# A change to a kernel

A Trainium2 kernel in Tile. Each change is traced through the code before it is run; then its result is given, and at the end why.

## The inputs

The reference program's inputs, by name, type and shape:

~~~text
x: float32 [1, 4096, 512]
ctx_1024: float32 [1, 3202, 512]
itok_BxS2_4_31999: int32 [1, 3202]
ctxb_2048x64: float32 [1, 3202, 64]
L0_xattn_A: float32 [64, 64]
L0_xattn_Bmat: float32 [512, 64]
L0_xattn_Cmat: float32 [64, 512]
L0_xattn_W_in: float32 [512, 512]
L0_xattn_b_in: float32 [512]
L0_xattn_W_qkv: float32 [1536, 512]
L0_xattn_b_qkv: float32 [1536]
L0_xattn_W_o: float32 [512, 512]
L0_xattn_b_o: float32 [512]
L0_xattn_W_prog: float32 [512, 64]
L0_xattn_b_prog: float32 [512]
L0_xattn_g1: float32 [512]
L0_xattn_beta1: float32 [512]
L0_xattn_g2: float32 [512]
L0_xattn_beta2: float32 [512]
~~~

## The kernel

This version passes the check below. Parts that the changes do not touch are left out, as marked.

~~~python
from contextlib import ExitStack
import concourse.bass as bass
import concourse.tile as tile
from concourse import mybir
from concourse.masks import make_identity
from concourse._compat import with_exitstack
F32 = mybir.dt.float32
BF16 = mybir.dt.bfloat16
I32 = mybir.dt.int32
AF = mybir.ActivationFunctionType
ALU = mybir.AluOpType
AX = mybir.AxisListType
PSUM = bass.MemoryType.PSUM
DRAM = bass.MemoryType.DRAM
T, S2, H, NH, HD, NS = 4096, 3202, 512, 8, 64, 64
P = 128
NC = H // P
NCH = 26
CK = 124
NDC = NCH // 2
GC = 4
QB = 512
NQB = T // QB
NT = QB // P
QU = QB // 2
LAG = 3
EPS = 1e-5
L = 16
WARM = 8
NCK = T // L // 2
TOL = 2.0**-21
def keys(c):
    return CK if c < GC else CK - 1
def key0(c):
    return c * (CK - 1) + min(c, GC)
@with_exitstack
def xattn_ssm_kernel(
    ctx: ExitStack,
    tc: tile.TileContext,
    x: bass.AP,
    ctx_in: bass.AP,
    ctxb: bass.AP,
    at: bass.AP,
    bmat: bass.AP,
    cmat: bass.AP,
    w_in: bass.AP,
    b_in: bass.AP,
    wqkv_t: bass.AP,
    b_qkv: bass.AP,
    wo_t: bass.AP,
    b_o: bass.AP,
    wprog_t: bass.AP,
    b_prog: bass.AP,
    g1: bass.AP,
    beta1: bass.AP,
    g2: bass.AP,
    beta2: bass.AP,
    out: bass.AP,
):
    nc = tc.nc
    dram = ctx.enter_context(tc.tile_pool(name="dram", bufs=1, space=DRAM))
    x1d = dram.tile([T, H], F32, name="x1d")
    kd = dram.tile([NC, NDC, P, 2 * CK], F32, name="kd")
    vd = dram.tile([NC, NDC, CK, 2, P], F32, name="vd")
    const = ctx.enter_context(tc.tile_pool(name="const", bufs=1))
    u = const.tile([P, L, NCK], F32, name="u")
    ident = const.tile([P, P], F32, name="ident")
    make_identity(nc, ident)
    ones = const.tile([P, HD], F32, name="ones")
    nc.vector.memset(ones, 1.0)
    neg_half = const.tile([P, 1], F32, name="neg_half")
    nc.gpsimd.memset(neg_half, -0.5)
    g1s = const.tile([P, NC], F32, name="g1s")
    be1s = const.tile([P, NC], F32, name="be1s")
# ... lines 75 to 82 stand in the diff
    modb = const.tile([P, H], F32, name="modb")
    a_t = const.tile([P, P], F32, name="a_t")
    nc.vector.memset(a_t, 0.0)
    actx = ctx.enter_context(ExitStack())
    kv = actx.enter_context(tc.tile_pool(name="kv", bufs=1))
# ... lines 88 to 108 stand in the diff
            return xh
        return scaled if later else scaled()
    def transposes(pool, tag, xh, n, name):
        tp = pool.tile([P, NC, P], F32, tag=tag, name=f"tp_{name}")
        for c in range(NC):
            nc.tensor.transpose(
# ... lines 115 to 296 stand in the diff
            xn = xnp.tile([P, NC, QU], F32, tag="xn", name=f"xn_{Q}_{half}")
            xns.append(xn)
            for t in range(NT // 2):
                r = Q * QB + half * QU + t * P
                xt = xp_.tile([P, H], F32, tag="x", name=f"x_{r}", bufs=3)
                nc.sync.dma_start(xt, x[r : r + P, :])
                yield False
                scaled = normalize(xt, P, f"x{r}", later=True)
                yield False
                yield False
                xh = scaled()
                yield False
                tp = transposes(ps_m, "m", xh, P, f"x{r}")
                yield True
                nc.scalar.copy(xn[:, :, t * P : (t + 1) * P], tp)
                yield False
                yield False
        for hp in range(NC):
            pq = ps_m.tile([P, 512], F32, tag="m", name=f"pq_{Q}_{hp}")
            for half in range(2):
                for i in range(NC):
                    nc.tensor.matmul(
                        pq[:, half * QU : (half + 1) * QU],
                        wq[:, i, hp * P : (hp + 1) * P],
                        xns[half][:, i, :],
                        start=(i == 0),
                        stop=(i == NC - 1),
                    )
            yield True
            t = qp.tile([P, QB], F32, tag="q", name=f"q_{Q}_{hp}")
            nc.scalar.activation(
                t, pq, AF.Identity, bias=bias[:, hp : hp + 1], scale=HD**-0.5
# ... lines 329 to 334 stand in the diff
        for b in range(2):
            for a in range(2):
                r = slice(a * HD, (a + 1) * HD)
                nc.tensor.matmul(
                    s[:n, a, b, :],
                    kts[(*w["at"][:2], c)][r, b * n : (b + 1) * n],
                    q[r],
                    start=True,
                    stop=True,
                )
        t = sp_.tile([CK, 2, 2, QU], F32, tag="s", name=f"p_{w['name']}_{c}")
        w["s"][c] = t
        w["ps"] = s
        nc.scalar.copy(t[:n], s[:n])
    def running(w, c):
        n, s = keys(2 * c), w["ps"]
        if c == 0:
            w["top"] = w["s"][0]
            return
        before = w["top"]
        if c == 1:
            w["top"] = accp.tile([CK, 2, 2, QU], F32, tag="top", name=f"top_{w['name']}")
        nc.vector.tensor_tensor(w["top"][:n], s[:n], before[:n], ALU.max)
    def maximum(w):
        m = small.tile([P, 2, 2], F32, tag="m", name=f"m_{w['name']}")
        tps = []
        for t in range(2):
            tp = ps_m.tile([P, 2, 2, CK], F32, tag="m", name=f"tt_{w['name']}_{t}")
            tps.append(tp)
            for a in range(2):
                for b in range(2):
                    nc.tensor.transpose(
                        tp[:, a, b, :],
                        w["top"][:, a, b, t * P : (t + 1) * P],
                        ident[:CK, :CK],
                    )
        yield
        for t in range(2):
            nc.vector.tensor_reduce(
                m[:, t, :], tps[t].rearrange("p a b k -> p a (b k)"), AX.X, ALU.max
            )
        yield
        mb = ps_b.tile([P, 2, QU], F32, tag="b", name=f"mb_{w['name']}")
        w["mb"] = mb
        for t in range(2):
            for a in range(2):
                nc.tensor.transpose(
                    mb[:CK, a, t * P : (t + 1) * P],
                    m[:, t, a : a + 1].to_broadcast([P, CK]),
                    ident,
                )
    def subtract(w, c):
        n, t = keys(2 * c), w["s"][c]
        nc.vector.tensor_tensor(
            t[:n],
            t[:n],
            w["mb"][:n].unsqueeze(2).to_broadcast([n, 2, 2, QU]),
            ALU.subtract,
        )
    def weights(w, c):
        n, t = keys(2 * c), w["s"][c]
        nc.scalar.activation(t[:n], t[:n], AF.Exp)
        if w["last"] and c in PE_SUMS:
            return
        before = w.get("acc")
        if before is None:
            w["acc"] = t
            return
        if c == 1:
            w["acc"] = accp.tile([CK, 2, 2, QU], F32, tag="acc", name=f"acc_{w['name']}")
        nc.gpsimd.tensor_tensor(w["acc"][:n], t[:n], before[:n], ALU.add)
    def product(w, c):
        n, t = keys(2 * c), w["s"].pop(c)
        if c == 0:
            w["po"] = ps_o.tile([P, 2, QU], F32, tag="o", name=f"po_{w['name']}")
        for b in range(2):
            for a in range(2):
                nc.tensor.matmul(
                    w["po"][a * HD : (a + 1) * HD, 0, :],
                    vts[(*w["at"][:2], c)][:n, b, a * HD : (a + 1) * HD],
                    t[:n, a, b, :],
                    start=(c == 0 and b == 0),
                    stop=(c == NDC - 1 and b == 1),
                )
        if w["last"] and c in PE_SUMS:
            if c == PE_SUMS[0]:
                w["pd"] = ps_m.tile([P, 512], F32, tag="m", name=f"pd_{w['name']}")
            sums(w["pd"], t, n, c == PE_SUMS[0], False)
    def sums(pd, t, n, start, stop):
        for b in range(2):
            for a in range(2):
                nc.tensor.matmul(
                    pd[a * HD : (a + 1) * HD, :QU],
                    ones[:n],
# ... lines 429 to 432 left out
    def finish_last(w):
        Q, hp, half = w["at"]
        o = o_t[Q, hp][:, half * QU : (half + 1) * QU]
        nc.scalar.copy(o, w["po"][:, 0, :])
        sums(w["pd"], w["acc"], CK, False, True)
        rd = op.tile([P, QU], F32, tag="rd", name="rd_last", bufs=1)
# ... lines 439 to 442 left out
        nc.vector.tensor_tensor(o, o, rd, ALU.mult)
    def finish(w):
        Q, hp, half = w["at"]
        name = w["name"]
        if half == 0:
            o_t[Q, hp] = op.tile([P, QB], F32, tag="o", name=f"o_{Q}_{hp}")
        o = o_t[Q, hp][:, half * QU : (half + 1) * QU]
        nc.scalar.copy(o, w["po"][:, 0, :])
        acc = w["acc"]
        both = accp.tile([CK, 2, QU], F32, tag="both", name=f"both_{name}", bufs=1)
        nc.gpsimd.tensor_tensor(both, acc[:, :, 0, :], acc[:, :, 1, :], ALU.add)
        yield False
        yield False
        pd = ps_m.tile([P, 2, 2, CK], F32, tag="m", name=f"pd_{name}")
        for t in range(2):
            for a in range(2):
                nc.tensor.transpose(
                    pd[:, t, a, :], both[:, a, t * P : (t + 1) * P], ident[:CK, :CK]
                )
        yield True
        rd = small.tile([P, 2, 2], F32, tag="rd", name=f"rd_{name}")
        nc.vector.tensor_reduce(rd, pd, AX.X, ALU.add)
        nc.vector.reciprocal(rd, rd)
        wide = op.tile([P, 2, 2, HD], F32, tag="rd", name=f"wide_{name}", bufs=1)
        nc.scalar.copy(wide, rd.unsqueeze(3).to_broadcast([P, 2, 2, HD]))
        yield False
        yield False
        rb = ps_m.tile([P, 512], F32, tag="m", name=f"rb_{name}")
        for t in range(2):
            nc.tensor.transpose(
                rb[:, t * P : (t + 1) * P],
                wide[:, t].rearrange("p a d -> p (a d)"),
                ident,
            )
        yield True
        nc.vector.tensor_tensor(o, o, rb[:, :QU], ALU.mult)
        yield False
    def project(Q, tiles=range(NT), pools=None):
        xp, n_x, n_t = pools or (xp_, 3, 1)
        for t in tiles:
            r = Q * QB + t * P
            xt = xp.tile([P, H], F32, tag="x", name=f"xr_{r}", bufs=n_x)
            nc.sync.dma_start(xt, x[r : r + P, :])
            yield False
            nc.gpsimd.tensor_tensor(xt, xt, rowb, ALU.add)
            pa = ps_m.tile([P, H], F32, tag="m", name=f"pa_{r}")
            for c in range(NC):
                nc.tensor.matmul(
                    pa,
                    o_t[Q, c][:, t * P : (t + 1) * P],
                    wo[:, c, :],
                    start=(c == 0),
                    stop=(c == NC - 1),
                )
            yield True
            x1 = xp.tile([P, H], F32, tag="x1", name=f"x1_{r}")
            nc.vector.tensor_tensor(x1, pa, xt, ALU.add)
            scaled = normalize(x1, P, f"y{r}", later=True)
            xs = x1
            if Q == NQB - 1:
                nc.gpsimd.tensor_tensor(xt, x1, modb, ALU.add)
                xs = xt
            yield False
            yield False
            yield False
            xh = scaled()
            yield False
            nc.sync.dma_start(x1d[r : r + P, :], xs)
            tp = transposes(ps_m, "m", xh, P, f"y{r}")
            yield True
            xn = xp.tile([P, NC, P], F32, tag="xn2", name=f"xn2_{r}", bufs=n_t)
            nc.scalar.copy(xn, tp)
            yield False
            yield False
            half, c0 = divmod(r // L, NCK)
            hs = slice(half * NS, (half + 1) * NS)
            pu = ps_m.tile([P, P], F32, tag="m", name=f"pu_{r}")
            for c in range(NC):
                nc.tensor.matmul(
                    pu[hs], wc[:, c, :], xn[:, c, :], start=(c == 0), stop=(c == NC - 1)
                )
            yield True
            nc.vector.tensor_scalar(
                u[hs, :, c0 : c0 + P // L].rearrange("s j c -> s c j"),
                pu[hs].rearrange("s (c j) -> s c j", j=L),
                bu[hs],
                None,
                ALU.add,
            )
            yield False
    kts, vts = {}, {}
    def load_k(i, c):
        Q, hp, half = units[i]
        if half == 0:
            t = kp.tile([P, 2 * CK], F32, tag="k", name=f"k_{Q}_{hp}_{c}")
            n = 2 * keys(2 * c)
            nc.sync.dma_start(t[:, :n], kd[hp, c, :, :n])
            kts[Q, hp, c] = t
    def load_v(i, c):
        Q, hp, half = units[i]
        if half == 0:
            t = kp.tile([CK, 2, P], F32, tag="v", name=f"v_{Q}_{hp}_{c}")
            n = keys(2 * c)
            nc.sync.dma_start(t[:n], vd[hp, c, :n])
            vts[Q, hp, c] = t
    units = [(Q, hp, half) for Q in range(NQB) for hp in range(NC) for half in range(2)]
    steps = [(i, c) for i in range(len(units)) for c in range(NDC)]
    AHEAD = 4
    PE_SUMS = range(2, NDC, 2)
    ws, first, rest = {}, [], []
    held = {}
    def at(k):
        if 0 <= k < len(steps):
            return ws[steps[k][0]], steps[k][1]
    def background(more=True):
        for k, g in enumerate((first, rest)):
            for again in range(2):
                if not g or not (more or held.get(k)):
                    break
                was = held.get(k)
                held[k] = next(g[0], None)
                if held[k] is None:
                    g.pop(0)
# ... lines 566 to 573 stand in the diff
        for g in range(len(steps) + NDC + LAG + 2):
            b = g - NDC - LAG
            if g + AHEAD < len(steps):
                load_k(*steps[g + AHEAD])
            if 0 <= b + AHEAD < len(steps):
                load_v(*steps[b + AHEAD])
            if g < len(steps):
                i, c = steps[g]
                Q, hp, half = units[i]
                if c == 0:
                    ws[i] = dict(
                        name=f"{Q}_{hp}_{half}", at=units[i], s={}, last=i == len(units) - 1,
                        q=qt[Q, hp][:, half * QU : (half + 1) * QU],
                    )
                    if (hp, half) == (1, 1) and Q + 1 < NQB:
                        rest.append(queries(Q + 1))
            now, prev, sub, exp, mul = at(g), at(g - 1), at(b), at(b - 1), at(b - 2)
            ends = {k: at(g - k)[0] for k in (1, 2, 3) if at(g - k) and at(g - k)[1] == NDC - 1}
            if 3 in ends and sub:
                subtract(*sub)
            if prev:
                running(*prev)
            if exp:
                weights(*exp)
            if now:
                scores(*now)
            if 3 not in ends and sub:
                subtract(*sub)
            if 2 in ends:
                next(ends[2]["max"])
            if mul:
                product(*mul)
                if mul[0]["last"] and mul[1] == NDC - 1:
                    finish_last(mul[0])
                elif mul[1] == NDC - 1:
                    first.append(finish(mul[0]))
                    if mul[0]["at"][1:] == (NC - 1, 1):
                        rest.insert(0, project(mul[0]["at"][0]))
            if 3 in ends:
                next(ends[3]["max"], None)
            background(more=1 not in ends)
            if 1 in ends:
                ends[1]["max"] = maximum(ends[1])
                next(ends[1]["max"])
        while first or rest:
            background()
    lctx.close()
    tp_ = ctx.enter_context(tc.tile_pool(name="tp_", bufs=1))
    x1r = x1d.rearrange("(v c j) o -> v j c o", v=2, j=L)
    outr = out.rearrange("(v c j) o -> v j c o", v=2, j=L)
    done = (NQB - 1) * QB // L - NCK
    rows = {}
    def fetch(v, j, c0, c1, name):
        if (v, j) not in rows or c0 == 0:
            rows[v, j] = tp_.tile([P, H], F32, tag="row", name=f"row_{name}_{v}_{j}", bufs=2 * L)
        t = rows[v, j][c0:c1]
        nc.sync.dma_start(t, x1r[v, j, c0:c1])
        if c0 == 0:
            nc.gpsimd.tensor_tensor(t, t, modb[:c1], ALU.add)
    tails = [project(NQB - 1, (t,), (tp_, NT, NT)) for t in range(NT)]
    for g in tails:
        next(g)
    for j in range(L):
        fetch(0, j, 0, NCK, "c")
        fetch(1, j, 0, done, "c")
    while tails:
        for g in list(tails):
            if next(g, None) is None:
                tails.remove(g)
    for j in range(L):
        fetch(1, j, done, NCK, "c")
    sp = tp_
    c2 = sp.tile([P, H], F32, name="c2")
    for k in (0, NS):
        nc.scalar.dma_start(c2[k : k + NS], cmat)
    a_half = sp.tile([P, P], F32, name="a_half")
    nc.vector.tensor_scalar(a_half, a_t, 0.5, None, ALU.mult)
    thp = ctx.enter_context(tc.tile_pool(name="thp", bufs=2))
    ps_z = ctx.enter_context(tc.tile_pool(name="ps_z", bufs=3, space=PSUM))
    ps_y = ctx.enter_context(tc.tile_pool(name="ps_y", bufs=3, space=PSUM))
# ... lines 654 to 656 left out
    nc.vector.tensor_copy(us[NS:, 0:1], u[:NS, L - 1, NCK - 1 :])
# ... lines 658 to 660 left out
    def move(dst, t):
        nc.vector.tensor_copy(dst[:, 1:], t[:, : NCK - 1])
        nc.vector.tensor_copy(dst[NS:, 0:1], t[:NS, NCK - 1 :])
    def sweep(first, start, name, each=None):
        banks = {}
        for j in range(first, L):
            q = j // 4
            if q not in banks:
                z = ps_z.tile([P, 4, NCK], F32, tag="z", name=f"z_{name}_{q}")
                if q:
                    nc.tensor.matmul(
                        z, a_t, u[:, 4 * q - 1 : 4 * q + 3, :], start=True, stop=True
                    )
                else:
                    nc.tensor.matmul(z[:, 0, :], a_t, us, start=True, stop=True)
                    nc.tensor.matmul(
                        z[:, 1:, :], a_t, u[:, :3, :], start=False, stop=True,
# ... lines 678 to 681 left out
            before = h[:, j - 1, :] if j > first else start
# ... lines 683 to 686 left out
            th = thp.tile([P, NCK], F32, tag="th", name=f"th_{name}_{j}")
            nc.scalar.activation(th, zj, AF.Tanh, scale=0.5)
            nc.vector.scalar_tensor_tensor(h[:, j, :], th, 1.0, zj, ALU.add, ALU.mult)
            if each is not None:
                each(j)
    def output(j, name):
        s = thp.tile([P, NCK], F32, tag="st", name=f"st_{name}_{j}")
        nc.vector.scalar_tensor_tensor(s, h[:, j, :], 0.5, u[:, j, :], ALU.mult, ALU.add)
        pys = []
        for v in range(2):
            r = slice(v * NS, (v + 1) * NS)
            py = ps_y.tile([P, H], F32, tag="y", name=f"py_{name}_{j}_{v}")
            pys.append(py)
            nc.tensor.matmul(py, s[r], c2[r], start=True, stop=True)
        for v, py in enumerate(pys):
            y = rows[v, j]
            nc.vector.tensor_tensor(y, py, y, ALU.add)
# ... lines 704 to 712 left out
    nc.vector.tensor_reduce(
        top, h[:, L - 1, :], AX.X, ALU.max, apply_absolute_value=True
    )
    nc.vector.tensor_scalar(top, top, TOL, None, ALU.mult)
# ... lines 717 to 720 left out
    nc.vector.tensor_scalar(df, df, -1.0, None, ALU.mult)
    nc.vector.tensor_scalar(df, df, top, None, ALU.is_le)
    nc.vector.tensor_tensor(ok, ok, df, ALU.mult)
    bad = sp.tile([P, 1], F32, name="bad")
    nc.vector.tensor_reduce(bad, ok, AX.X, ALU.add, negate=True)
    nc.vector.tensor_scalar(bad, bad, float(NCK), None, ALU.add)
    pbad = ps_y.tile([P, H], F32, tag="y", name="pbad")
    nc.tensor.matmul(pbad[0:1, 0:1], bad, ones[:, 0:1], start=True, stop=True)
# ... lines 729 to 743 left out
_INS = [
# ... lines 745 to 751 left out
    (_L + "b_in", _columns),
    (_L + "W_qkv", lambda a: a.T),
    (_L + "b_qkv", _columns),
    (_L + "W_o", lambda a: a.T),
    (_L + "b_o", None),
    (_L + "W_prog", lambda a: a.T),
    (_L + "b_prog", lambda a: a.reshape(1, -1)),
    (_L + "g1", _columns),
    (_L + "beta1", _columns),
    (_L + "g2", _columns),
    (_L + "beta2", _columns),
]
def kernel(**inputs):
# ... lines 765 to 767 left out
    from concourse import mybir as _mybir
    from concourse.bass_utils import run_bass_kernel_spmd as _run
    nc = _bacc.Bacc("TRN2", target_bir_lowering=False, num_devices=1)
    arrays, args = {}, []
    for name, lay in _INS:
# ... lines 773 to 775 left out
        args.append(
            nc.dram_tensor(
                f"in_{name}_dram", a.shape, _mybir.dt.from_np(a.dtype), kind="ExternalInput"
            ).ap()
        )
    args.append(nc.dram_tensor("out_dram", (T, H), F32, kind="ExternalOutput").ap())
# ... lines 782 to 784 left out
    return r.results[0]["out_dram"].reshape(1, T, H)
~~~

## The check

Each version is built for the chip and then run in the instruction-level simulator with its race detector on. The run must end, and the outputs must be finite and agree with the reference within bounds. A version can fail by a data race, a semaphore race, a deadlock, NaN or inf, wrong values, a read of memory that it has not written, or a refusal by the build. The simulator fills memory that was never written with NaN and refuses most reads of bytes that still belong to an earlier tile. Tile gives a tile its slot at its first write; tiles of one tag take their slots in the order in which the code first writes them, while other ready work may be reordered; a deadlock over slots is found when the kernel is built.

## Change 1, to the kernel above

~~~diff
--- before.py
+++ after.py
@@ -75,8 +75,6 @@
     g2s = const.tile([P, NC], F32, name="g2s")
     be2s = const.tile([P, NC], F32, name="be2s")
     bqkv = const.tile([P, 3 * NC], F32, name="bqkv")
-    for t, src in ((g1s, g1), (be1s, beta1), (g2s, g2), (be2s, beta2), (bqkv, b_qkv)):
-        nc.sync.dma_start(t, src)
     wc = const.tile([P, NC, NS], F32, name="wc")
     bu = const.tile([P, 1], F32, name="bu")
     rowb = const.tile([P, H], F32, name="rowb")
@@ -88,21 +86,22 @@
     wq = kv.tile([P, NC, H], F32, name="wq")
     wo = kv.tile([P, NC, H], F32, name="wo")
     ln = actx.enter_context(tc.tile_pool(name="ln", bufs=2))
-    def normalize(xt, n, name, later=False):
-        st = ln.tile([P, nc.vector.BN_STATS_DIM], F32, tag="st", name=f"st_{name}")
+    def normalize(xt, n, name, later=False, pool=None):
+        pool = pool or ln
+        st = pool.tile([P, nc.vector.BN_STATS_DIM], F32, tag="st", name=f"st_{name}")
         nc.vector.bn_stats(st[:n], xt[:n])
-        mv = ln.tile([P, nc.vector.BN_AGGR_DIM], F32, tag="mv", name=f"mv_{name}")
+        mv = pool.tile([P, nc.vector.BN_AGGR_DIM], F32, tag="mv", name=f"mv_{name}")
         nc.vector.bn_aggr(mv[:n], st[:n])
-        ve = ln.tile([P, 1], F32, tag="ve", name=f"ve_{name}")
+        ve = pool.tile([P, 1], F32, tag="ve", name=f"ve_{name}")
         nc.gpsimd.tensor_scalar(ve[:n], mv[:n, 1:2], EPS, None, ALU.add)
-        rstd = ln.tile([P, 1], F32, tag="rstd", name=f"rstd_{name}")
+        rstd = pool.tile([P, 1], F32, tag="rstd", name=f"rstd_{name}")
         nc.gpsimd.tensor_tensor(rstd[:n], ve[:n], neg_half[:n], ALU.pow)
-        nmr = ln.tile([P, 1], F32, tag="nmr", name=f"nmr_{name}")
+        nmr = pool.tile([P, 1], F32, tag="nmr", name=f"nmr_{name}")
         nc.gpsimd.tensor_scalar(
             nmr[:n], mv[:n, 0:1], rstd[:n], -1.0, ALU.mult, ALU.mult
         )
         def scaled():
-            xh = ln.tile([P, H], F32, tag="xh", name=f"xh_{name}")
+            xh = pool.tile([P, H], F32, tag="xh", name=f"xh_{name}")
             nc.scalar.activation(
                 xh[:n], xt[:n], AF.Identity, bias=nmr[:n], scale=rstd[:n]
             )
@@ -115,182 +114,11 @@
                 tp[:, c, :n], xh[:n, c * P : (c + 1) * P], ident[:n, :n]
             )
         return tp[:, :, :n]
-    prep = ExitStack()
-    kps = prep.enter_context(tc.tile_pool(name="kps", bufs=2, space=PSUM))
-    wp = prep.enter_context(tc.tile_pool(name="wkv", bufs=1))
-    cin = prep.enter_context(tc.tile_pool(name="cin", bufs=3))
-    ctp = prep.enter_context(tc.tile_pool(name="cT", bufs=2))
-    wk = wp.tile([P, NC, H], F32, name="wk")
-    wv = wp.tile([P, NC, H], F32, name="wv")
-    wsrc = wqkv_t.rearrange("(c p) o -> p c o", p=P)
-    nc.scalar.dma_start(wk, wsrc[:, :, H : 2 * H])
-    nc.scalar.dma_start(wv, wsrc[:, :, 2 * H : 3 * H])
-    nc.scalar.dma_start(wq, wsrc[:, :, 0:H])
-    nc.scalar.dma_start(wo, wo_t.rearrange("(c p) o -> p c o", p=P))
-    bias = const.tile([P, 3 * NC], F32, name="bias")
-    for k, w in ((1, wk), (2, wv), (0, wq)):
-        pb = kps.tile([P, 512], F32, tag="t", name=f"pb_{k}")
-        for o in range(NC):
-            for i in range(NC):
-                nc.tensor.matmul(
-                    pb[:, o : o + 1],
-                    w[:, i, o * P : (o + 1) * P],
-                    be1s[:, i : i + 1],
-                    start=(i == 0),
-                    stop=(i == NC - 1),
-                )
-        nc.vector.tensor_tensor(
-            bias[:, k * NC : (k + 1) * NC],
-            pb[:, :NC],
-            bqkv[:, k * NC : (k + 1) * NC],
-            ALU.add,
-        )
-        for i in range(NC):
-            nc.vector.tensor_scalar(
-                w[:, i, :], w[:, i, :], g1s[:, i : i + 1], None, ALU.mult
-            )
-    nc.vector.tensor_scalar(bias[:, :NC], bias[:, :NC], HD**-0.5, None, ALU.mult)
-    for g in range(0, NCH, GC):
-        chunks = range(g, min(g + GC, NCH))
-        k0 = key0(g)
-        n_g = sum(keys(c) for c in chunks)
-        ct = ctp.tile([P, NC, GC * CK], F32, tag="ct", name=f"ct_{g}")
-        for c in chunks:
-            n, o = keys(c), key0(c) - k0
-            xt = cin.tile([CK, H], F32, tag="cx", name=f"cx_{c}")
-            nc.sync.dma_start(xt[:n], ctx_in[key0(c) : key0(c) + n, :])
-            xh = normalize(xt, n, f"c{c}")
-            copy = nc.vector.tensor_copy if c % 2 else nc.scalar.copy
-            copy(ct[:, :, o : o + n], transposes(kps, "t", xh, n, f"c{c}"))
-            pv = kps.tile([P, 512], F32, tag="v", name=f"pv_{c}")
-            for i in range(NC):
-                nc.tensor.matmul(
-                    pv[:n, :H],
-                    ct[:, i, o : o + n],
-                    wv[:, i, :],
-                    start=(i == 0),
-                    stop=(i == NC - 1),
-                )
-            vs = cin.tile([CK, NC, P], F32, tag="vs", name=f"vs_{c}")
-            nc.scalar.copy(vs[:n], pv[:n, :H])
-            nc.sync.dma_start(
-                vd[:, c // 2, :n, c % 2, :].rearrange("h p d -> p h d"), vs[:n]
-            )
-        for hp in range(NC):
-            pk = kps.tile([P, 512], F32, tag="k", name=f"pk_{g}_{hp}", bufs=3)
-            for i in range(NC):
-                nc.tensor.matmul(
-                    pk[:, :n_g],
-                    wk[:, i, hp * P : (hp + 1) * P],
-                    ct[:, i, :n_g],
-                    start=(i == 0),
-                    stop=(i == NC - 1),
-                )
-            ks = cin.tile([P, GC * CK], F32, tag="ks", name=f"ks_{g}_{hp}")
-            nc.scalar.activation(
-                ks[:, :n_g], pk[:, :n_g], AF.Identity, bias=bias[:, NC + hp : NC + hp + 1]
-            )
-            for c in chunks[::2]:
-                n, o = 2 * keys(c), key0(c) - k0
-                nc.sync.dma_start(kd[hp, c // 2, :, :n], ks[:, o : o + n])
-    prep.close()
-    ps_m = actx.enter_context(tc.tile_pool(name="ps_m", bufs=2, space=PSUM))
-    lctx = ExitStack()
-    ps_s = lctx.enter_context(tc.tile_pool(name="ps_s", bufs=2, space=PSUM))
-    ps_b = lctx.enter_context(tc.tile_pool(name="ps_b", bufs=1, space=PSUM))
-    ps_o = lctx.enter_context(tc.tile_pool(name="ps_o", bufs=1, space=PSUM))
-    with tc.tile_pool(name="prep", bufs=1) as pp:
-        for k in (0, NS):
-            nc.scalar.dma_start(a_t[k : k + NS, k : k + NS], at)
-        win = pp.tile([P, NC, H], F32, name="win")
-        nc.scalar.dma_start(win, w_in.rearrange("(c p) i -> p c i", p=P))
-        bm = pp.tile([P, NC, NS], F32, name="bm")
-        nc.scalar.dma_start(bm, bmat.rearrange("(c p) s -> p c s", p=P))
-        bi = pp.tile([P, NC], F32, name="bi")
-        nc.scalar.dma_start(bi, b_in)
-        pb = ps_o.tile([P, 512], F32, tag="o", name="pb")
-        for c in range(NC):
-            nc.tensor.matmul(
-                pb[:NS, 0:1], bm[:, c, :], bi[:, c : c + 1], start=(c == 0), stop=False
-            )
-        for i in range(NC):
-            pw = ps_m.tile([P, 512], F32, tag="m", name=f"pw_{i}")
-            for c in range(NC):
-                nc.tensor.matmul(
-                    pw[:, :NS],
-                    win[:, c, i * P : (i + 1) * P],
-                    bm[:, c, :],
-                    start=(c == 0),
-                    stop=(c == NC - 1),
-                )
-            nc.vector.tensor_copy(wc[:, i, :], pw[:, :NS])
-        for i in range(NC):
-            nc.tensor.matmul(
-                pb[:NS, 0:1], wc[:, i, :], be2s[:, i : i + 1], start=False, stop=(i == NC - 1)
-            )
-        for k in (0, NS):
-            nc.vector.tensor_copy(bu[k : k + NS], pb[:NS, 0:1])
-        for i in range(NC):
-            nc.vector.tensor_scalar(
-                wc[:, i, :], wc[:, i, :], g2s[:, i : i + 1], None, ALU.mult
-            )
-        cb = pp.tile([CK, NCH, NS], F32, name="cb")
-        a = GC * CK
-        nc.scalar.dma_start(
-            cb[:, :GC, :], ctxb[:a, :].rearrange("(c p) d -> p c d", p=CK)
-        )
-        nc.scalar.dma_start(
-            cb[: CK - 1, GC:, :], ctxb[a:, :].rearrange("(c p) d -> p c d", p=CK - 1)
-        )
-        wp_t = pp.tile([NS, H], F32, name="wp_t")
-        nc.scalar.dma_start(wp_t, wprog_t)
-        bp = pp.tile([1, 2, H], F32, name="bp")
-        nc.scalar.dma_start(bp[:, 0, :], b_prog)
-        nc.scalar.dma_start(bp[:, 1, :], b_o.rearrange("(a h) -> a h", a=1))
-        pm = ps_m.tile([P, 512], F32, tag="m", name="pm")
-        for c in range(NCH):
-            n = keys(c)
-            nc.tensor.matmul(
-                pm[:NS, 0:1],
-                cb[:n, c, :],
-                ones[:n, 0:1],
-                start=(c == 0),
-                stop=(c == NCH - 1),
-            )
-        mean = pp.tile([NS, 1], F32, name="mean")
-        nc.vector.tensor_scalar(mean, pm[:NS, 0:1], 1.0 / S2, None, ALU.mult)
-        ones_row = pp.tile([1, P], F32, name="ones_row")
-        nc.vector.memset(ones_row, 1.0)
-        def rows(dst, k, name, terms):
-            pr = ps_m.tile([P, 512], F32, tag="m", name=f"pr_{name}")
-            for i, (left, right) in enumerate(terms):
-                nc.tensor.matmul(
-                    pr[0:1, :], left, right, start=(i == 0), stop=(i == len(terms) - 1)
-                )
-            row = pp.tile([1, H], F32, name=f"row_{name}")
-            nc.vector.tensor_tensor(row, pr[0:1, :], bp[:, k, :], ALU.add)
-            pmod = ps_m.tile([P, 512], F32, tag="m", name=f"pmod_{name}")
-            nc.tensor.matmul(pmod, ones_row, row, start=True, stop=True)
-            nc.vector.tensor_copy(dst, pmod)
-        rows(modb, 0, "mod", [(mean, wp_t)])
-        rows(
-            rowb,
-            1,
-            "o",
-            [
-                (bias[:, 2 * NC + c : 2 * NC + c + 1], wo[:, c, :])
-                for c in range(NC)
-            ],
-        )
     xp_ = actx.enter_context(tc.tile_pool(name="xp", bufs=2))
     xnp = actx.enter_context(tc.tile_pool(name="xnp", bufs=2))
     qp = actx.enter_context(tc.tile_pool(name="qp", bufs=6))
-    accp = actx.enter_context(tc.tile_pool(name="accp", bufs=2))
-    op = actx.enter_context(tc.tile_pool(name="op", bufs=6))
-    small = actx.enter_context(tc.tile_pool(name="small", bufs=2))
-    kp = lctx.enter_context(tc.tile_pool(name="kp", bufs=NDC))
-    sp_ = lctx.enter_context(tc.tile_pool(name="sp_", bufs=NDC + LAG + 4))
-    qt, o_t = {}, {}
+    ps_m = actx.enter_context(tc.tile_pool(name="ps_m", bufs=2, space=PSUM))
+    qt = {}
     def queries(Q):
         xns = []
         for half in range(2):
@@ -329,6 +157,243 @@
             )
             qt[Q, hp] = t
             yield False
+    prep = ExitStack()
+    kps = prep.enter_context(tc.tile_pool(name="kps", bufs=2, space=PSUM))
+    wp = prep.enter_context(tc.tile_pool(name="wkv", bufs=1))
+    cin = prep.enter_context(tc.tile_pool(name="cin", bufs=3))
+    ctp = prep.enter_context(tc.tile_pool(name="cT", bufs=2))
+    wsrc = wqkv_t.rearrange("(c p) o -> p c o", p=P)
+    bias = const.tile([P, 3 * NC], F32, name="bias")
+    wk = wp.tile([P, NC, H], F32, name="wk")
+    wv = wp.tile([P, NC, H], F32, name="wv")
+    raw = [wp.tile([P, NC, H], F32, name=f"w{k}") for k in "qkv"]
+    def fetch_w(k):
+        nc.scalar.dma_start(raw[k], wsrc[:, :, k * H : (k + 1) * H])
+    def gain(k, w):
+        for i in range(NC):
+            nc.vector.tensor_scalar(
+                w[:, i, :], raw[k][:, i, :], g1s[:, i : i + 1], None, ALU.mult
+            )
+    def shift(k):
+        pr = ps_m.tile([P, 512], F32, tag="m", name=f"pr_{k}")
+        for i in range(NC):
+            nc.tensor.matmul(
+                pr[0:1, :], be1s[:, i : i + 1], raw[k][:, i, :],
+                start=(i == 0), stop=(i == NC - 1),
+            )
+        yield
+        row = wp.tile([1, H], F32, name=f"shift_{k}")
+        nc.vector.tensor_copy(row, pr[0:1, :])
+        yield
+        pb = ps_m.tile([P, 512], F32, tag="m", name=f"pb_{k}")
+        for o in range(NC):
+            nc.tensor.matmul(
+                pb[:, o : o + 1], row[:, o * P : (o + 1) * P], ones[0:1, 0:1],
+                start=True, stop=True,
+            )
+        yield
+        nc.vector.tensor_tensor(
+            bias[:, k * NC : (k + 1) * NC],
+            pb[:, :NC],
+            bqkv[:, k * NC : (k + 1) * NC],
+            ALU.add,
+        )
+        yield
+    def side():
+        fetch_w(0)
+        yield from shift(2)
+        nc.scalar.dma_start(wo, wo_t.rearrange("(c p) o -> p c o", p=P))
+        yield
+        gain(0, wq)
+        yield from shift(0)
+        nc.vector.tensor_scalar(bias[:, :NC], bias[:, :NC], HD**-0.5, None, ALU.mult)
+        win = wp.tile([P, NC, H], F32, name="win")
+        nc.scalar.dma_start(win, w_in.rearrange("(c p) i -> p c i", p=P))
+        bm = wp.tile([P, NC, NS], F32, name="bm")
+        nc.scalar.dma_start(bm, bmat.rearrange("(c p) s -> p c s", p=P))
+        bi = wp.tile([P, NC], F32, name="bi")
+        nc.scalar.dma_start(bi, b_in)
+        cb = wp.tile([CK, NCH, NS], F32, name="cb")
+        a = GC * CK
+        nc.scalar.dma_start(
+            cb[:, :GC, :], ctxb[:a, :].rearrange("(c p) d -> p c d", p=CK)
+        )
+        nc.scalar.dma_start(
+            cb[: CK - 1, GC:, :], ctxb[a:, :].rearrange("(c p) d -> p c d", p=CK - 1)
+        )
+        for _ in range(6):
+            yield
+        nc.scalar.dma_start(rowb, b_o.rearrange("(a h) -> a h", a=1).to_broadcast([P, H]))
+        nc.scalar.dma_start(modb, b_prog.to_broadcast([P, H]))
+        wp_t = wp.tile([NS, H], F32, name="wp_t")
+        nc.scalar.dma_start(wp_t, wprog_t)
+        for k in (0, NS):
+            nc.scalar.dma_start(a_t[k : k + NS, k : k + NS], at)
+        pw = ps_m.tile([P, 512], F32, tag="m", name="pw")
+        for c in range(NC):
+            nc.tensor.matmul(
+                pw[:NS, :], bm[:, c, :], win[:, c, :], start=(c == 0), stop=(c == NC - 1)
+            )
+        yield
+        wct = wp.tile([NS, H], F32, name="wct")
+        nc.vector.tensor_copy(wct, pw[:NS, :])
+        yield
+        pt = ps_m.tile([P, NC, P], F32, tag="m", name="pt")
+        for i in range(NC):
+            nc.tensor.transpose(
+                pt[:, i, :NS], wct[:, i * P : (i + 1) * P], ident[:NS, :NS]
+            )
+        yield
+        wcr = wp.tile([P, NC, NS], F32, name="wcr")
+        nc.vector.tensor_copy(wcr, pt[:, :, :NS])
+        for i in range(NC):
+            nc.vector.tensor_scalar(
+                wc[:, i, :], wcr[:, i, :], g2s[:, i : i + 1], None, ALU.mult
+            )
+        yield
+        pb = ps_m.tile([P, 512], F32, tag="m", name="pb")
+        for c in range(NC):
+            nc.tensor.matmul(
+                pb[:NS, 0:1], bm[:, c, :], bi[:, c : c + 1], start=(c == 0), stop=False
+            )
+        for i in range(NC):
+            nc.tensor.matmul(
+                pb[:NS, 0:1], wcr[:, i, :], be2s[:, i : i + 1], start=False, stop=(i == NC - 1)
+            )
+        yield
+        for k in (0, NS):
+            nc.vector.tensor_copy(bu[k : k + NS], pb[:NS, 0:1])
+        sums = wp.tile([CK, 2, NS], F32, name="sums")
+        nc.vector.tensor_reduce(
+            sums[:, 0, :], cb[:, :GC, :].rearrange("p c d -> p d c"), AX.X, ALU.add
+        )
+        nc.vector.tensor_reduce(
+            sums[: CK - 1, 1, :],
+            cb[: CK - 1, GC:, :].rearrange("p c d -> p d c"),
+            AX.X,
+            ALU.add,
+        )
+        yield
+        pm = ps_m.tile([P, 512], F32, tag="m", name="pm")
+        for i, n in enumerate((CK, CK - 1)):
+            nc.tensor.matmul(
+                pm[:NS, 0:1], sums[:n, i, :], ones[:n, 0:1], start=(i == 0), stop=(i == 1)
+            )
+        yield
+        mean = wp.tile([NS, 1], F32, name="mean")
+        nc.vector.tensor_scalar(mean, pm[:NS, 0:1], 1.0 / S2, None, ALU.mult)
+        yield
+        for dst, terms in (
+            (modb, [(mean, wp_t)]),
+            (rowb, [(bias[:, 2 * NC + c : 2 * NC + c + 1], wo[:, c, :]) for c in range(NC)]),
+        ):
+            pr = ps_m.tile([P, 512], F32, tag="m", name="pr")
+            for i, (left, right) in enumerate(terms):
+                nc.tensor.matmul(
+                    pr, left.to_broadcast([left.shape[0], P]), right,
+                    start=(i == 0), stop=(i == len(terms) - 1),
+                )
+            yield
+            nc.vector.tensor_tensor(dst, pr, dst, ALU.add)
+            yield
+        yield from queries(0)
+    cxs, xhs, cts = {}, {}, {}
+    def load_chunk(c):
+        if c < NCH:
+            n = keys(c)
+            xt = cin.tile([CK, H], F32, tag="cx", name=f"cx_{c}", bufs=5)
+            nc.sync.dma_start(xt[:n], ctx_in[key0(c) : key0(c) + n, :])
+            cxs[c] = xt
+    def norm_chunk(c):
+        if c < NCH:
+            xhs[c] = normalize(cxs.pop(c), keys(c), f"c{c}", pool=cin)
+    def turn_chunk(c):
+        if c < NCH:
+            g, n = c // GC, keys(c)
+            if c % GC == 0:
+                cts[g] = ctp.tile([P, NC, GC * CK], F32, tag="ct", name=f"ct_{g}")
+            o = key0(c) - key0(g * GC)
+            copy = nc.vector.tensor_copy if c % 2 else nc.scalar.copy
+            copy(cts[g][:, :, o : o + n], transposes(kps, "t", xhs.pop(c), n, f"c{c}"))
+    with tc.manual_schedule():
+        load_chunk(0)
+        nc.scalar.dma_start(g1s, g1)
+        fetch_w(2)
+        load_chunk(1)
+        for t, src in ((be1s, beta1), (bqkv, b_qkv), (g2s, g2), (be2s, beta2)):
+            nc.sync.dma_start(t, src)
+        load_chunk(2)
+        fetch_w(1)
+        load_chunk(3)
+        norm_chunk(0)
+        norm_chunk(1)
+        turn_chunk(0)
+        gain(2, wv)
+        turn_chunk(1)
+        norm_chunk(2)
+        work = side()
+        first = shift(1)
+        for c in range(NCH):
+            load_chunk(c + 4)
+            norm_chunk(c + 3)
+            g, n = c // GC, keys(c)
+            ct, o = cts[g], key0(c) - key0(g * GC)
+            pv = kps.tile([P, 512], F32, tag="v", name=f"pv_{c}")
+            for i in range(NC):
+                nc.tensor.matmul(
+                    pv[:n, :H],
+                    ct[:, i, o : o + n],
+                    wv[:, i, :],
+                    start=(i == 0),
+                    stop=(i == NC - 1),
+                )
+            turn_chunk(c + 2)
+            vs = cin.tile([CK, NC, P], F32, tag="vs", name=f"vs_{c}")
+            nc.scalar.copy(vs[:n], pv[:n, :H])
+            nc.sync.dma_start(
+                vd[:, c // 2, :n, c % 2, :].rearrange("h p d -> p h d"), vs[:n]
+            )
+            if c < GC:
+                if c == 0:
+                    gain(1, wk)
+                next(first)
+            else:
+                next(work, None)
+            if c % GC < GC - 1 and c < NCH - 1:
+                continue
+            n_g = o + n
+            for hp in range(NC):
+                pk = kps.tile([P, 512], F32, tag="k", name=f"pk_{g}_{hp}")
+                for i in range(NC):
+                    nc.tensor.matmul(
+                        pk[:, :n_g],
+                        wk[:, i, hp * P : (hp + 1) * P],
+                        ct[:, i, :n_g],
+                        start=(i == 0),
+                        stop=(i == NC - 1),
+                    )
+                ks = cin.tile([P, GC * CK], F32, tag="ks", name=f"ks_{g}_{hp}")
+                nc.scalar.activation(
+                    ks[:, :n_g], pk[:, :n_g], AF.Identity, bias=bias[:, NC + hp : NC + hp + 1]
+                )
+                for b in range(g * GC, c + 1, 2):
+                    m, k = 2 * keys(b), key0(b) - key0(g * GC)
+                    nc.sync.dma_start(kd[hp, b // 2, :, :m], ks[:, k : k + m])
+                for _ in range(2 if g > 2 else 1):
+                    next(work, None)
+        left = sum(1 for _ in work)
+        assert left < 12, left
+    prep.close()
+    lctx = ExitStack()
+    ps_s = lctx.enter_context(tc.tile_pool(name="ps_s", bufs=2, space=PSUM))
+    ps_b = lctx.enter_context(tc.tile_pool(name="ps_b", bufs=1, space=PSUM))
+    ps_o = lctx.enter_context(tc.tile_pool(name="ps_o", bufs=1, space=PSUM))
+    accp = actx.enter_context(tc.tile_pool(name="accp", bufs=2))
+    op = actx.enter_context(tc.tile_pool(name="op", bufs=6))
+    small = actx.enter_context(tc.tile_pool(name="small", bufs=2))
+    kp = lctx.enter_context(tc.tile_pool(name="kp", bufs=NDC))
+    sp_ = lctx.enter_context(tc.tile_pool(name="sp_", bufs=NDC + LAG + 4))
+    o_t = {}
     def scores(w, c):
         n, q = keys(2 * c), w["q"]
         s = ps_s.tile([P, 2, 2, QU], F32, tag="s", name=f"s_{w['name']}_{c}")
@@ -566,8 +631,6 @@
                     continue
                 if not was:
                     break
-    for _ in queries(0):
-        pass
     with tc.manual_schedule():
         for g in range(AHEAD):
             load_k(*steps[g])
~~~

### Trace

1. The diff, hunk by hunk.
- Hunk 1 removes the five parameter loads into `g1s`, `be1s`, `g2s`, `be2s`, `bqkv`.
- Hunk 2 gives `normalize` a `pool` argument, so `st`, `mv`, `ve`, `rstd`, `nmr`, `xh` can come from `cin`.
- Hunk 3 removes the old preparation; `ps_m` (2 bufs, tag `m`) opens early and `queries` moves ahead.
- Hunk 4 adds pool `wkv` (bufs=1) with `wk`, `wv`, three `raw` tiles, side tiles; the generators `shift` and `side`; a chunk loop under `tc.manual_schedule()`; tag `k` of `kps` falls from 3 to 2 bufs; the later pools open after `prep.close()`.
- Hunk 5 removes the `queries(0)` loop.

2. PSUM space. During preparation `ps_m` holds 2 banks and `kps` holds tags `t`, `v`, `k` at 2 each: 2 + 6 = 8 banks. Each tile is at most 2 KiB (`[P, NC, P]` F32 is 512 words). After `prep.close()`: `ps_s` 2 x 4 KiB = 4 banks, `ps_b` 1, `ps_o` 1, `ps_m` 2, again 8. It fits exactly, with none left.

3. SBUF space in preparation. `wkv` needs about 40 KiB for `wk`, `wv` and the raw tiles if each has its own bytes, plus `win` 8, `cb` 6.5, the shift rows 6, others about 7. `cin` is near 28 KiB, `ctp` 15.5, and constants, `kv`, `xp`, `xnp`, `qp`, `ln` about 67. The sum is near 178 KiB against about 208 usable, so space is no obstacle.

4. Who writes the parameters now? `nc.scalar.dma_start(g1s, g1)` comes before `gain(2, wv)`, and the loop over `((be1s, beta1), (bqkv, b_qkv), (g2s, g2), (be2s, beta2))` comes before `shift(1)` starts. All five have writers ahead of their readers in the code, and Tile puts the waits on them.

5. Is `bias` for K ready at the first `ks`? `shift(1)` has four yields: after the row matmuls, the copy, the four column matmuls, and the add. `next(first)` runs at c = 0, 1, 2, 3. The fourth call emits the add and comes before the `hp` loop of c = 3, so group 0 reads a written bias.

6. Does `side` finish? Yields: `shift(2)` 4, one after `wo`, `shift(0)` 4, six idle ones, eight from `pw` to `mean`, four in the last loop: 27. `queries(0)` gives 4 tiles x 7 = 28 and 4 x 2 = 8, total 63. Calls: c = 4..25 gives 22, groups 0..2 give 12, groups 3..6 give 4 x 4 x 2 = 32, total 66. So `left` is 0 and `assert left < 12` holds; `qt[0, hp]` exists before the main loop.

7. Chunk buffers. At c = 0, `load_chunk(4)` takes the fifth `cx` slot. At c = 1, `load_chunk(5)` reuses chunk 0's slot, whose readers were emitted long before. `xh`: `norm_chunk(c + 3)` comes after `turn_chunk(c + 1)` of the previous trip, so two are live of three. `ct`: c = 6 makes `turn_chunk(8)` open group 2 on group 0's slot, last read by the `pk` matmuls of c = 3. None of these waits looks forward in program order.

8. Which slots do the weight tiles get? The lines are
`wk = wp.tile([P, NC, H], F32, name="wk")`,
`wv = wp.tile([P, NC, H], F32, name="wv")`,
`raw = [wp.tile([P, NC, H], F32, name=f"w{k}") for k in "qkv"]`.
The raw names expand to `wq`, `wk`, `wv`. None has a tag, and the pool has bufs=1. A tile without a tag is grouped under its name, normally that of the variable, and tiles of one group share the pool's `bufs` slots. So raw[1] falls with `wk`, and raw[2] with `wv`, one slot per pair. The raw `wq` is alone in this pool; the final `wq` lives in `kv`.

9. First write in the group `wv`. `fetch_w(2)` emits `nc.scalar.dma_start(raw[k], ...)`, so raw[2] takes the only slot. Next comes `gain(2, wv)`:
`nc.vector.tensor_scalar(w[:, i, :], raw[k][:, i, :], g1s[:, i : i + 1], None, ALU.mult)`.
At i = 0 it writes `wv` for the first time, so it needs the slot raw[2] holds. raw[2] is released only after its last accessor. Its accessors include this very instruction as a reader, the i = 1..3 instructions after it, and the matmuls of `shift(2)`, which `side` emits only from c = 3 on. The write waits for a release that waits for the write.

10. Could the scheduler get round it? No reordering helps: the gain instruction is both the reader of the old tile and the first writer of the new one. Under `manual_schedule` the later `shift(2)` matmuls also stand behind `pv` matmuls that read `wv`. The group `wk` has the same cycle: `fetch_w(1)`, then `gain(1, wk)` reading raw[1].

11. Does the other reading of the default tag, strictly the assigned variable, change this? Then the three raw tiles would share one slot under `raw`. `fetch_w(1)` would wait for raw[2]'s release after `shift(2)`, whose matmuls are emitted after those of `shift(1)`, which read raw[1]; on an in-order Tensor queue the cycle remains. Only if untagged tiles with equal names each get a private slot does it go away, and no printed line shows that.

12. The remaining places. `left.to_broadcast([left.shape[0], P])` repeats a column along the free dimension with step 0 and leaves dim 0 alone. The `shift` columns in one bank each use `start=True, stop=True`, so cleared bits lose no sums; the Trainium skill's PSUM page says that `first_mm` clears bits and not data. `pm` contracts 124 partitions, then 123, so the unwritten `sums[123, 1, :]` is not read.

13. Weighing. Buffers, counts and PSUM close. The shared names in a one-slot pool do not: the first `gain` must wait for its own input's release, which is certain on every schedule and would be found when the kernel is built. The forecast is a deadlock over slots.

Verdict before the run: it deadlocks (chance of passing: 12 in 100).

### Result

The version deadlocked.

~~~text
DeadlockException: Deadlock detected!
Tile wv_118 (needed by I-170, InstTensorScalarPtr from kernel.py::174) is waiting for a slot of tag 'wv' (without tag= or offset=, a tile's tag is its name) of pool 'wkv' (bufs=1); all of that tag's slots are held by wv_121.
If the tiles on a line above must be live at the same time, raise bufs= for their tag or give some of them another tag.
  line 845, in kernel: with _tile.TileContext(nc) as tc:
~~~

## Trying a fix

Steps 8 and 9 found this: `wv_118` is the final `wv`, `wv_121` is raw[2], I-170 is the first write of `gain(2, wv)`, and bufs=1 is pool `wkv`'s. Distinct raw names supply separate slots, curing the `wk` pair too.

~~~diff
--- before.py
+++ after.py
@@ -167,5 +167,5 @@
     wk = wp.tile([P, NC, H], F32, name="wk")
     wv = wp.tile([P, NC, H], F32, name="wv")
-    raw = [wp.tile([P, NC, H], F32, name=f"w{k}") for k in "qkv"]
+    raw = [wp.tile([P, NC, H], F32, name=f"raw_{k}") for k in "qkv"]
     def fetch_w(k):
         nc.scalar.dma_start(raw[k], wsrc[:, :, k * H : (k + 1) * H])
~~~

The names `raw_q`, `raw_k` and `raw_v` occur nowhere else in `wkv`, so each gain has a separate input and output slot. The two added slots cost 16 KiB; with all five weight tiles counted, preparation stays near 180 KiB against about 208. The call counts and PSUM totals are untouched. The remaining risk is a fault that the build never reached, such as a refused broadcast or a wait between the interleaved generators, but none shows in the printed order. Chance of passing: 84 in 100.

The patched version passed the check.

The run bears out the renamed tiles: the build no longer deadlocks, and the check finds no second fault. It does not test the `wk` pair by itself, measure the space that preparation takes, or prove any hunk alone, and the patched version was not run on a chip. The near 180 KiB given before the run agrees with the trace's own figures: step 3 already counts 40 KiB for the five weight tiles, and its terms add up to about 178 KiB. The patch cures the fault, adds no order and keeps the whole change. It gives up 16 KiB per partition.

## Why change 1 failed

The deciding rule comes from the message: without `tag=` or `offset=`, a tile's tag is its name. In a pool like `wkv`, with `bufs=1` and no `bufs=` on the tiles themselves, two such tiles of one name therefore cannot be live together, and an instruction that reads one and first writes the other waits for itself. Before the change each weight was scaled in place, `w[:, i, :]` to `w[:, i, :]`, so there was no second tile.

On a chip. The build stops while the instructions are being ordered, so no program exists and nothing reaches a chip.

The trace in hindsight. Steps 8 and 9 decided it, and they hold. Step 8 hedged with "normally that of the variable", and step 11 weighed other readings; the message settles that the tag is the name, so step 11's alternatives fall away. The cycle on `wk` in step 10 follows by the same rule, though the build stopped before naming it. Recounted, step 6 has 27 + 28 + 8 = 63 yields against 66 calls, and step 2 has 8 banks in each phase.

To carry over. When a change turns an in-place update into source and result tiles, expand every generated tile name, since a tile without `tag=` or `offset=` has its name as its tag, and check that no tag needs more tiles live together than it has slots (`bufs`). With `bufs=1`, the source and the result of one instruction, when they are two tiles, may not share a tag.
